# A change to a kernel

A Trainium2 kernel in raw Bass. Each change is traced through the code before it is run; then its result is given, and at the end why.

## The inputs

The reference program's inputs, by name, type and shape:

~~~text
x: float32 [8, 256, 512]
ctx_2048: float32 [8, 256, 512]
L0_attn_Wq: float32 [2048, 512]
L0_attn_bq: float32 [2048]
L0_attn_Wk: float32 [512, 512]
L0_attn_bk: float32 [512]
L0_attn_Wv: float32 [512, 512]
L0_attn_bv: float32 [512]
L0_attn_Wo: float32 [512, 2048]
L0_xattn_ssm_kernel: float32 [32, 512]
L0_xattn_D: float32 [32]
L0_ffn_gate_w: float32 [1408, 512]
L0_ffn_up_w: float32 [1408, 512]
L0_ffn_down_w: float32 [512, 1408]
L0_ffn_gate_s: float32 [1408]
L0_ffn_up_s: float32 [1408]
L0_ffn_down_s: float32 [512]
L1_attn_Wqkv: float32 [512, 1536]
L1_attn_q_ln_scale: float32 [512]
L1_attn_k_ln_scale: float32 [512]
L1_attn_out_W: float32 [512, 512]
L1_xattn_gamma: float32 []
L1_ffn_Wr: float32 [512, 8]
L1_ffn_br: float32 [8]
L1_ffn_Wd: float32 [8, 512, 16]
L1_ffn_bd: float32 [8, 16]
L1_ffn_Wu: float32 [8, 16, 512]
L1_ffn_bu: float32 [8, 512]
~~~

## The kernel

This version passes the check below. Parts that the changes do not touch are left out, as marked.

~~~python
from contextlib import ExitStack
import concourse.bass as bass
from concourse import mybir
P = 128
B, S, D = 8, 256, 512
T = S // P
KT = D // P
EPS = 1e-5
RING = 3 * 2 * D
F32 = mybir.dt.float32
F32R = mybir.dt.float32r
ALU = mybir.AluOpType
ACT = mybir.ActivationFunctionType
AX = mybir.AxisListType
class Core:
    def __init__(self, nc, ctx):
        self.nc = nc
        self.sems = []
        self.x0 = ctx.enter_context(nc.sbuf_tensor("x0", [P, T, D], F32))
# ... lines 20 to 46 left out
class Split:
# ... lines 48 to 52 left out
    def load(self, sp, start=0, end=None):
# ... lines 54 to 56 left out
    def round_hi(self, act, start, end):
        for n in range(start, end):
            act.wait_ge(self.loaded[n % self.depth], 16 * (n // self.depth + 1))
            act.activation(self.pieces[n][1], self.buf(n), ACT.Copy).then_inc(self.hi_done, 1)
# ... lines 61 to 64 left out
class Ahead:
    def __init__(self, core, name, src, weights=(), size=RING, depth=None):
        self.core, self.src, self.weights, self.size, self.depth = core, src, weights, size, depth or RING // size
        self.x_loaded = core.nc.alloc_semaphore(name=f"{name}_x_loaded0")
        self.loaded = [core.nc.alloc_semaphore(name=f"{name}_w_loaded{i}") for i in range(self.depth if weights else 0)]
# ... lines 70 to 80 left out
class Transposed:
    def __init__(self, core, ctx, name, src, ahead):
        nc = core.nc
        self.core, self.src = core, src
        sb = lambda n, s, dt: ctx.enter_context(nc.sbuf_tensor(f"{name}_{n}", s, dt))
# ... lines 86 to 90 left out
        self.turned = core.sem(f"{name}_x_turned")
# ... lines 92 to 107 left out
    def round_hi(self, act, b, u, halves=(0, 1)):
        for r in halves:
            act.wait_ge(self.turned, 2 * b + r + 1)
            act.activation(self.hi[u][:, 2 * r:2 * r + 2, :], self.bank[:], ACT.Copy).then_inc(self.hi_done, 1)
# ... lines 112 to 118 left out
class Norm:
    def __init__(self, core, ctx, name, dst):
        nc = core.nc
        self.core, self.dst = core, dst
        sb = lambda n, s: ctx.enter_context(nc.sbuf_tensor(f"{name}_{n}", s, F32))
        self.r = sb("r", [P, T, D])
        self.stats = sb("stats", [P, T, 6])
        self.mv = sb("mv", [P, T, 2])
        self.rstd = sb("rstd", [P, T])
        self.added = core.sem(f"{name}_added")
        self.stats_done = core.sem(f"{name}_stats_done")
        self.stats_seen = core.sem(f"{name}_stats_seen")
        self.mv_done = core.sem(f"{name}_mv_done")
        self.eps_added = core.sem(f"{name}_eps_added")
        self.rstd_done = core.sem(f"{name}_rstd_done")
        self.y_done = core.sem(f"{name}_y_done")
# ... lines 135 to 143 left out
    def power(self, pool, b):
        pool.wait_ge(self.mv_done, T * b + T)
        wait_from(pool, self.y_done, T * b)
        pool.tensor_tensor(self.rstd[:], self.mv[:, :, 1], self.core.eps[:], ALU.add).then_inc(self.eps_added, 1)
        pool.wait_ge(self.eps_added, b + 1)
        pool.tensor_tensor(self.rstd[:], self.rstd[:], self.core.minus_half[:], ALU.pow).then_inc(self.rstd_done, 1)
    def apply(self, dve, b, r=None):
        r = r or self.r
        dve.wait_ge(self.rstd_done, b + 1)
        for t in range(T):
            dve.tensor_scalar(r[:, t, :], r[:, t, :], self.mv[:, t, 0:1], self.rstd[:, t:t + 1],
                              ALU.subtract, ALU.mult).then_inc(self.y_done, 1)
    def wait_stored(self, eng, b):
        wait_from(eng, self.stored, 16 * b)
    def store(self, sp, b, row=None, r=None):
        sp.wait_ge(self.y_done, T * b + T)
        sp.dma_start(rows(self.dst, b if row is None else row), (r or self.r)[:]).then_inc(self.stored, 16)
# ... lines 161 to 184 left out
def l0_keys_values(core, ahead, after, kv, x, bk, bv):
    nc = core.nc
    with ExitStack() as ctx:
        sb = lambda n, s, dt=F32: ctx.enter_context(nc.sbuf_tensor(n, s, dt))
        pb = lambda n, s: ctx.enter_context(nc.psum_tensor(n, s, F32))
        W = KVH * HD
# ... lines 191 to 199 left out
        v_ps = [pb(f"v_ps{t}", [P, W]) for t in range(T)]
# ... lines 201 to 304 left out
def l0_attention(core, ahead, after, kv, x, y, bq):
    nc = core.nc
    NP = H0 // 2
    with ExitStack() as ctx:
        sb = lambda n, s, dt=F32: ctx.enter_context(nc.sbuf_tensor(n, s, dt))
        pb = lambda n, s: ctx.enter_context(nc.psum_tensor(n, s, F32))
# ... lines 311 to 329 left out
        def steps(b, first):
            for p in range(NP):
                yield p, ([(b, p - 1)] if p else [] if first else [(b - 1, NP - 1)]), \
                    ([(b, p - 2)] if p >= 2 else [] if first else [(b - 1, NP - 2 + p)])
        with nc.Block() as block:
# ... lines 335 to 357 left out
            def _(act):
                xt.round_hi(act, 0, 0)
                split.round_hi(act, 0, 2)
                def scale(b, p):
# ... lines 362 to 364 left out
                    for t in range(T):
                        for h in range(2):
                            act.activation(at[:, t, h * HD:(h + 1) * HD], a_ps[t][:, h, 0:HD], ACT.Copy,
                                           scale=rn[:, t, h:h + 1]).then_inc(at_done, 1)
# ... lines 369 to 524 left out
def pad_kernels(core, kernel, dskip, padded):
    nc = core.nc
    with nc.sbuf_tensor("kpad", [HC, PAD + D], F32) as kpad, nc.sbuf_tensor("dcol", [HC, 1], F32) as dcol:
        zeroed, loaded, added, stored = (core.sem(f"kpad_{n}") for n in ("zeroed", "loaded", "added", "stored"))
# ... lines 529 to 556 left out
def l0_mixer(core, ahead, after, x, y, ctx_rev, padded, gs, us, ds):
    nc = core.nc
    with ExitStack() as ctx:
        sb = lambda n, s, dt=F32: ctx.enter_context(nc.sbuf_tensor(n, s, dt))
        pb = lambda n, s: ctx.enter_context(nc.psum_tensor(n, s, F32))
# ... lines 562 to 584 left out
        d_ps = [pb(f"d_ps{t}", [P, D]) for t in range(T)]
# ... lines 586 to 598 left out
        gu_mm, sg_done, hm_done, hh_done, hl_done, d_mm, d_scaled, added = (s(n) for n in (
# ... lines 600 to 625 left out
        with nc.Block() as block:
            @block.sync
            def _(sp):
                def windows(h):
                    row = padded[h:h + 1, 1:1 + D]
# ... lines 631 to 641 left out
                def context(p):
                    if p > 2:
                        sp.wait_ge(c_turned, p)
                    sp.dma_start(crow[:], pair_rows(ctx_rev, p)).then_inc(c_loaded, 16)
                def store(m):
                    sp.wait_ge(y3_done, T * m + T)
                    for t in range(T):
                        sp.dma_start(pair_rows(y, T * m + t), xb[m % 3][:, t, :]).then_inc(stored[m % 3], 16)
# ... lines 650 to 789 left out
            def _(dve):
# ... lines 791 to 799 left out
                def sums(h):
# ... lines 801 to 860 left out
                def apply(m):
                    dve.wait_ge(rstd3_done, m + 1)
                    r = xb[m % 3]
                    for t in range(T):
                        dve.tensor_scalar(r[:, t, :], r[:, t, :], mv3[:, t, 0:1], rstd3[:, t:t + 1],
                                          ALU.subtract, ALU.mult).then_inc(y3_done, 1)
# ... lines 867 to 897 left out
            def _(pe):
# ... lines 899 to 906 left out
                def turn_c(p):
                    pe.wait_ge(*((ahead.x_loaded, 32) if p < 2 else (c_loaded, 16 * (p - 1))))
                    src = core.x0[:, p, :] if p < 2 else crow[:]
# ... lines 910 to 994 left out
NG, GH = 4, 4
# ... lines 996 to 1000 left out
def l1_attention(core, ahead, after, x, y, q_scale, k_scale):
    nc = core.nc
    with ExitStack() as ctx:
        sb = lambda n, s, dt=F32: ctx.enter_context(nc.sbuf_tensor(n, s, dt))
        pb = lambda n, s: ctx.enter_context(nc.psum_tensor(n, s, F32))
# ... lines 1006 to 1020 left out
        mv = sb("qk_mv", [P, T, 2, 2])
        rstd = sb("qk_rstd", [P, T, 2])
# ... lines 1023 to 1030 left out
        sums = [sb(f"sums{i}", [P, T, GH]) for i in range(2)]
# ... lines 1032 to 1038 left out
        v_ps = pb("v_out_ps", [P, S])
# ... lines 1040 to 1049 left out
        st_done, mv_done, ve_done, rstd_done = (s(n) for n in ("st_done", "mv_done", "ve_done", "rstd_done"))
        rq_done, kn_done, q_turned, k_turned = s("rq_done"), s("kn_done"), s("q_turned"), s("k_turned")
        q_copied, k_copied = s("q_copied"), s("k_copied")
        s_mm, masked = s("s_mm"), s("masked")
        mx_done, nb_done, e_done, rs_done, pn_done = (s(n) for n in (
            "mx_done", "nb_done", "e_done", "rs_done", "pn_done"))
        pt_mm, pa_copied, pd_copied = s("pt_mm"), s("pa_copied"), s("pd_copied")
        pv_mm, oh_done, ol_done = (s(n) for n in ("pv_mm", "oh_done", "ol_done"))
        def steps():
            for b in range(B):
                for g in range(NG):
                    yield b, b % 2, g, NG * b + g
# ... lines 1062 to 1073 left out
        with nc.Block() as block:
            @block.sync
            def _(sp):
                def load(b):
                    sp.dma_start(xb[b % 2][:], rows(x, b)).then_inc(x_loaded[b % 2], 16)
                def residual(b):
                    sp.dma_start(norm.r[:], rows(x, b)).then_inc(xr_loaded, 16)
# ... lines 1081 to 1101 left out
            def _(pool):
# ... lines 1103 to 1125 left out
                def normalise(n, t):
                    tile = p[n % 3][:, :, part[t]]
                    pool.wait_ge(rs_done, T * n + t + 1)
                    r = rs[n % 2][:, t, :].unsqueeze(2).to_broadcast([P, GH, P + t * P])
                    pool.tensor_tensor(tile, tile, r, ALU.mult).then_inc(pn_done, 1)
# ... lines 1131 to 1144 left out
            def _(act):
# ... lines 1146 to 1162 left out
                def exps(b, u, n, t):
                    i = n % 2
                    act.wait_ge(nb_done, T * n + t + 1)
                    for h in range(GH):
                        act.activation(p[n % 3][:, h, part[t]], p[n % 3][:, h, part[t]], ACT.Exp, bias=nb[i][:, t, h:h + 1],
                                       scale=rq[u][:, t:t + 1], accum_out=sums[i][:, t, h:h + 1]).then_inc(e_done, 1)
# ... lines 1169 to 1218 left out
            def _(dve):
                def lo_x(b, r):
                    dve.wait_ge(xh_done, 2 * b + r + 1)
                    turned = lambda tile: tile[b % 2][:, 2 * r:2 * r + 2, :].rearrange("p k (t n) -> p (k t) n", t=T)
                    dve.tensor_tensor(turned(xl), x_bank(b, r), turned(xh), ALU.subtract).then_inc(xl_done, 1)
                def centre(b, t, i):
                    n, out, row = T * b + t, (qn, kn)[i][t], (qs_row, ks_row)[i]
# ... lines 1226 to 1257 left out
                def reciprocals(n, t):
                    dve.wait_ge(e_done, 8 * n + 4 * (t + 1))
                    if n >= 2:
                        dve.wait_ge(pn_done, T * (n - 2) + t + 1)
                    dve.reciprocal(rs[n % 2][:, t, :], sums[n % 2][:, t, :]).then_inc(rs_done, 1)
                def copy_pt(n):
                    dve.wait_ge(pt_mm, 3 * n + 3)
                    if n >= 2:
                        dve.wait_ge(pv_mm, n - 1)
                    dve.tensor_copy(pT[n % 2][:, :, 2 * P:3 * P], p_bank_of[2]).then_inc(pd_copied, 1)
                def lo_out(n):
                    b, g = divmod(n, NG)
                    dve.wait_ge(oh_done, n + 1)
                    dve.tensor_tensor(ol[b % 2][:, g, :], v_ps[:], oh[b % 2][:, g, :], ALU.subtract).then_inc(ol_done, 1)
                def residual(b, t):
                    if t == 0:
                        dve.wait_ge(xr_loaded, 16 * b + 16)
                    dve.wait_ge(o_mm, T * b + t + 1)
                    dve.tensor_tensor(norm.r[:, t, :], p_ps[t][:], norm.r[:, t, :], ALU.add).then_inc(p_free[t], 1)
# ... lines 1277 to 1336 left out
            def _(pe):
# ... lines 1338 to 1389 left out
                def scores(b, u, g, n):
# ... lines 1391 to 1404 left out
                    last.then_inc(s_mm, 1)
# ... lines 1406 to 1416 left out
                def values(n):
# ... lines 1418 to 1431 left out
                    last.then_inc(pv_mm, 1)
# ... lines 1433 to 1477 left out
HX, CX = S // 32, 32
HT = P // CX
XSCALE = CX ** -0.5
NQ = D // P
STEPS = T * NQ * HT // 2
UNITS = 2 * STEPS
LEAD = 11
NPT = 12
# ... lines 1486 to 1492 stand in the diff
        pb = lambda n, s: ctx.enter_context(nc.psum_tensor(n, s, F32))
        xs = [core.x0, sb("e_x1", [P, T, D])]
        xr = [sb(f"e_xr{u}", [P, T, D]) for u in range(2)]
        cs = [ahead.buf(0), sb("e_c1", [P, T, D])]
        xh = [sb(f"e_xh{u}", [P, T, D], F32R) for u in range(2)]
        ch = [sb(f"e_ch{u}", [P, T, D], F32R) for u in range(2)]
        xl, cl = sb("e_xl", [P, T, D], F32R), sb("e_cl", [P, T, D], F32R)
        qs = [sb(f"qs{u}", [P, T, HT, D], F32R) for u in range(2)]
        ks = [sb(f"ks{u}", [P, T, HT, D], F32R) for u in range(2)]
        vt = [sb(f"e_vt{u}", [P, LB, S]) for u in range(2)]
        nbx = [sb(f"e_nbx{i}", [P, NQ, P]) for i in range(2)]
# ... lines 1504 to 1511 stand in the diff
        st5, mv5, rstd5 = sb("e_st", [P, T, 6]), sb("e_mv", [P, T, 2]), sb("e_rstd", [P, T])
        st6, mv6, rstd6 = sb("f_st", [P, T, 6]), sb("f_mv", [P, T, 2]), sb("f_rstd", [P, T])
        wrd = sb("wrd", [P, KT, E + E * R])
        wu, bup = sb("f_wu", [P, D]), sb("f_bu", [P, D])
        bias = sb("f_bias", [P, 1, E + E * R])
# ... lines 1517 to 1532 left out
        v_ps, d_ps = pb("e_v_ps", [P, D]), pb("e_d_ps", [P, D])
        s = lambda n: core.sem("e_" + n)
        x_loaded, c_loaded, g_loaded = [ahead.x_loaded, s("x1")], [ahead.loaded[0], s("c1")], s("g_loaded")
        r_loaded, stored = [s("r_loaded0"), s("r_loaded1")], s("stored")
        set_up, scale_set, x_scaled = s("set_up"), s("scale_set"), s("x_scaled")
# ... lines 1538 to 1545 stand in the diff
        f = lambda n: core.sem("f_" + n)
        w_loaded, up_loaded, prepared, zeroed = f("w_loaded"), f("up_loaded"), f("prepared"), f("zeroed")
        x_turned, xT_done, h_mm, shifted, gate_exp = f("x_turned"), f("xT_done"), f("h_mm"), f("shifted"), f("gate_exp")
        hw_done, h_turned, hT_done, o_mm = f("hw_done"), f("h_turned"), f("hT_done"), f("o_mm")
        lh_done, largest_done = f("lh_done"), f("largest_done")
        den_done, gates_done, carried = f("den_done"), f("gates_done"), f("carried")
        top_done, index_done, chosen_done = f("top_done"), f("index_done"), f("chosen_done")
        tsum_done, share_done, pick_done, w_done = f("tsum_done"), f("share_done"), f("pick_done"), f("w_done")
# ... lines 1554 to 1580 stand in the diff
                place[use] = len(place)
        def slot(kind, n):
            return a_ps[place[kind, n] % 2]
        def unit(u):
            b, rest = divmod(u, UNITS)
            t, rest = divmod(rest, UNITS // 2)
            return b, t, rest // HT, rest % HT
        def pair(n):
            b, rest = divmod(n, STEPS)
            t, rest = divmod(rest, STEPS // 2)
# ... lines 1591 to 1593 left out
        def take_lo(eng, b, n):
            hi, done, lo, src, mine = ((xh, xh_done, xl, xs, xl_done) if n == "xl" else (ch, ch_done, cl, cs, cl_done))
            eng.wait_ge(done, b + 1)
            if b:
                for j in range(HT):
                    eng.wait_ge(stacked[j], 16 * 6 * b)
            eng.tensor_tensor(lo[:], src[b % 2][:], hi[b % 2][:], ALU.subtract).then_inc(mine, 1)
        with nc.Block() as block:
            @block.sync
            def _(sp):
                def load(b):
                    sp.dma_start(cs[b % 2][:], rows(ctx_in, b)).then_inc(c_loaded[b % 2], 16)
                    sp.dma_start(xs[b % 2][:], rows(x, b)).then_inc(x_loaded[b % 2], 16)
                def stack(b):
                    sp.wait_ge(xl_done, b + 1)
                    sp.wait_ge(cl_done, b + 1)
                    if b >= 2:
                        sp.wait_ge(s_mm, UNITS * (b - 1))
                    for j in range(HT):
                        for dst, plan in ((qs, (xh[b % 2], xl, xh[b % 2])), (ks, (ch[b % 2], ch[b % 2], cl))):
                            for r, src in enumerate(plan):
                                sp.dma_start(dst[b % 2][r * CX:(r + 1) * CX, :, j, :].bitcast(F32),
                                             src[j * CX:(j + 1) * CX, :, :].bitcast(F32)).then_inc(stacked[j], 16)
                def residual(b):
                    if b >= 2:
                        sp.wait_ge(added5, T * (b - 1))
                    sp.dma_start(xr[b % 2][:], rows(x, b)).then_inc(r_loaded[b % 2], 16)
# ... lines 1621 to 1626 stand in the diff
                    sp.wait_ge(xl_done, b - 1)
                    load(b)
                load(1)
                sp.dma_start(gcol[:], gamma.partition_broadcast(P)).then_inc(g_loaded, 16)
                stack(0)
                next_load(2)
                residual(0)
                with nc.allow_non_contiguous_dma(reason="rows of 8 router weights, once"):
                    sp.dma_start(wrd[:, :, 0:E], wr.rearrange("(k p) n -> p k n", p=P)).then_inc(w_loaded, 16)
                sp.dma_start(wrd[:, :, E:], wdn.rearrange("(k p) n -> p k n", p=P)).then_inc(w_loaded, 16)
                sp.dma_start(bias[:, 0, 0:E], br.partition_broadcast(P)).then_inc(w_loaded, 16)
                sp.dma_start(bias[:, 0, E:], bd.partition_broadcast(P)).then_inc(w_loaded, 16)
# ... lines 1639 to 1654 stand in the diff
                def scale_x(b):
                    in_buffer(pool, x_loaded, b)
                    pool.tensor_tensor(xs[b % 2][:], xs[b % 2][:], scale[:].unsqueeze(2).to_broadcast([P, T, D]), ALU.mult)\
# ... lines 1658 to 1679 stand in the diff
                pool.memset(w[:], 0.0).then_inc(prepared, 1)
# ... lines 1681 to 1701 stand in the diff
                    done, src, dst = (xh_done, xs, xh) if n == "xh" else (ch_done, cs, ch)
                    if n == "xh":
                        act.wait_ge(x_scaled, b + 1)
                    else:
                        in_buffer(act, c_loaded, b)
                    if b >= 2:
                        act.wait_ge(a_mm, STEPS * (b - 1))
                        for j in range(HT):
                            act.wait_ge(stacked[j], 16 * 6 * (b - 1))
                    act.activation(dst[b % 2][:], src[b % 2][:], ACT.Copy).then_inc(done, 1)
                def context(b):
                    act.wait_ge(c_turned, b + 1)
                    if b >= 2:
                        act.wait_ge(pv_mm, T * NQ * (b - 1))
                    act.activation(vt[b % 2][:].rearrange("p k s -> p (k s)"),
                                   slot("context", b)[:].rearrange("p r n -> p (r n)"), ACT.Copy).then_inc(vt_done, 1)
                def round_largest(n):
                    act.wait_ge(n_turned, n + 1)
# ... lines 1720 to 1738 stand in the diff
                        act.wait_ge(h_mm, b)
                    act.activation(xT[:].rearrange("p k s -> p (k s)"),
                                   slot("x", b)[:].rearrange("p r n -> p (r n)"), ACT.Copy).then_inc(xT_done, 1)
# ... lines 1742 to 1746 left out
                def hidden(b):
# ... lines 1748 to 1750 left out
                    bank = slot("turned", b)
                    act.activation(hwT[:], bank[:, 0, 0:S], ACT.Copy).then_inc(hT_done, 1)
                    act.activation(wT[:], bank[:, 0, S:2 * S], ACT.Copy).then_inc(hT_done, 1)
# ... lines 1754 to 1778 stand in the diff
                def maxima(n):
                    b, t, q, jj = pair(n)
                    half = n // (STEPS // 2)
                    dve.wait_ge(a_mm, n + 1)
                    if half >= 2:
# ... lines 1784 to 1799 stand in the diff
                        dve.bn_stats(st[:, t, :], rr[b % 2][:, t, :]).then_inc(st_done, 1)
# ... lines 1801 to 1811 stand in the diff
                        dve.wait_ge(hw_done, T * b)
                    h_ps = slot("hidden", b)[:, 0, 0:T * (E + E * R)].rearrange("p (t n) -> p t n", t=T)
                    dve.tensor_tensor(lh[:], h_ps, bias[:].to_broadcast([P, T, E + E * R]), ALU.add).then_inc(lh_done, 1)
# ... lines 1815 to 1817 left out
                    dve.tensor_tensor(lh[:, :, 0:E], lh[:, :, 0:E], largest[:].unsqueeze(2).to_broadcast([P, T, E]),
                                      ALU.subtract).then_inc(shifted, 1)
                def gate(b):
                    dve.wait_ge(gate_exp, b + 1)
                    dve.tensor_reduce(den[:], ex[:], AX.X, ALU.add).then_inc(den_done, 1)
                    dve.wait_ge(den_done, 2 * b + 1)
                    dve.reciprocal(rden[:], den[:]).then_inc(den_done, 1)
                    dve.wait_ge(den_done, 2 * b + 2)
                    dve.tensor_tensor(gates[:], ex[:], rden[:].unsqueeze(2).to_broadcast([P, T, E]),
                                      ALU.mult).then_inc(gates_done, 1)
                def choose(b):
# ... lines 1829 to 1836 left out
                    dve.tensor_tensor(tsum[:], top[:, :, 0], top[:, :, 1], ALU.add).then_inc(tsum_done, 1)
                def picks(b):
# ... lines 1839 to 1841 left out
                    dve.reciprocal(tsum[:], tsum[:]).then_inc(tsum_done, 1)
# ... lines 1843 to 1847 left out
                    dve.tensor_tensor(share[:], top[:, :, 0:TOPK], tsum[:].unsqueeze(2).to_broadcast([P, T, TOPK]),
                                      ALU.mult).then_inc(share_done, 1)
                def weigh(b):
                    dve.wait_ge(pick_done, 2 * b + 1)
                    dve.wait_ge(share_done, b + 1)
                    dve.tensor_tensor(pick[:], pick[:], share[:].unsqueeze(3).to_broadcast([P, T, TOPK, E]),
                                      ALU.mult).then_inc(pick_done, 1)
# ... lines 1855 to 1857 left out
                    dve.tensor_tensor(w[:, :, 0:E], pick[:, :, 0, :], pick[:, :, 1, :], ALU.add).then_inc(w_done, 1)
                    dve.wait_ge(w_done, b + 1)
                    for t in range(T):
                        dve.scalar_tensor_tensor(hw[:, t, :].rearrange("p (e r) -> p e r", r=R),
                                                 lh[:, t, E:].rearrange("p (e r) -> p e r", r=R), 0.0,
                                                 w[:, t, 0:E].unsqueeze(2).to_broadcast([P, E, R]),
                                                 ALU.max, ALU.mult).then_inc(hw_done, 1)
                def add_experts(b):
                    dve.wait_ge(o_mm, b + 1)
                    dve.tensor_tensor(rr[b % 2][:], slot("out", b)[:], rr[b % 2][:], ALU.add).then_inc(added6, 1)
                for u in range(2):
                    dve.memset(ks[u][KX - 1:KX, :, :, :].bitcast(F32), 1.0).then_inc(set_up, 1)
                take_lo(dve, 0, "cl")
                take_lo(dve, 0, "xl")
# ... lines 1872 to 1880 stand in the diff
                    if b == 0 and step == 0:
# ... lines 1882 to 1901 stand in the diff
            def _(pe):
                read = [None, None]
                def take(kind, n, *freed):
                    i = place[kind, n] % 2
# ... lines 1906 to 1909 left out
                def turn_context(b):
                    in_buffer(pe, c_loaded, b)
                    bank = take("context", b, vt_done, b + 1)
                    for k in range(LB):
                        for t in range(T):
                            last = pe.transpose(bank[:, k // 2, (k % 2 * T + t) * P:(k % 2 * T + t + 1) * P],
                                                cs[b % 2][:, t, k * P:(k + 1) * P], core.ident[:])
                    last.then_inc(c_turned, 1)
                def rough_scores(n):
                    b, t, q, jj = pair(n)
                    if t == q == jj == 0:
                        pe.wait_ge(xh_done, b + 1)
                        pe.wait_ge(ch_done, b + 1)
                    bank = take("pair", n, nb_done, n + 1)
                    for i in range(2):
                        j = 2 * jj + i
                        d = slice(j * CX, (j + 1) * CX)
                        last = pe.matmul(bank[:, i, :], xh[b % 2][d, t, q * P:(q + 1) * P], ch[b % 2][d, t, :],
                                         start=True, stop=True, skip_group_check=True, tile_position=(j * CX, 0))
                    last.then_inc(a_mm, 1)
                def turn_largest(n):
                    pe.wait_ge(nb_done, STEPS // 2 * (n + 1))
                    bank = take("largest", n, nbr_done, n + 1)
                    for q in range(NQ):
                        last = pe.transpose(bank[:, 0, q * P:(q + 1) * P], nbx[n % 2][:, q, :], core.ident[:])
                    last.then_inc(n_turned, 1)
                def scores(u):
                    b, t, k, j = unit(u)
                    if k == 0:
                        pe.wait_ge(stacked[j], 16 * 6 * (b + 1))
                        pe.wait_ge(biased, 16 * HT * (T * b + t + 1))
                    if u >= 2:
                        pe.wait_ge(e_done, u - 1)
                    pe.matmul(s_ps[u % 2][:], ks[b % 2][0:KX, t, j, k * P:(k + 1) * P], qs[b % 2][0:KX, t, j, :],
                              start=True, stop=True).then_inc(s_mm, 1)
                def values(n):
# ... lines 1946 to 1952 stand in the diff
                        e = t * P + j * CX
                        pe.matmul(v_ps[j * CX:(j + 1) * CX, :], vt[b % 2][:, k, e:e + CX], pT[(HT * n + j) % NPT][:],
                                  start=(k == 0), stop=(k == NQ - 1), skip_group_check=True, tile_position=(0, j * CX))
                    for j in range(HT):
                        last = pe.matmul(d_ps[j * CX:(j + 1) * CX, :], ones[:], pT[(HT * n + j) % NPT][:],
                                         start=(k == 0), stop=(k == NQ - 1), skip_group_check=True,
                                         tile_position=(0, j * CX))
                    last.then_inc(pv_mm, 1)
                def turn_x(b):
                    pe.wait_ge(y5_done, T * b + T)
                    bank = take("x", b, xT_done, b + 1)
                    for k in range(KT):
                        for t in range(T):
                            last = pe.transpose(bank[:, k // 2, (k % 2 * T + t) * P:(k % 2 * T + t + 1) * P],
                                                rr[b % 2][:, t, k * P:(k + 1) * P], core.ident[:])
# ... lines 1968 to 1978 left out
                def turn_hidden(b):
                    pe.wait_ge(hw_done, T * b + T)
                    bank = take("turned", b, hT_done, 2 * b + 2)
                    for t in range(T):
                        pe.transpose(bank[:, 0, t * P:(t + 1) * P], hw[:, t, :], core.ident[:])
                        last = pe.transpose(bank[:, 0, S + t * P:S + (t + 1) * P], w[:, t, :], core.ident[:])
                    last.then_inc(h_turned, 1)
                def out(b):
# ... lines 1987 to 1989 left out
                    for t in range(T):
                        pe.matmul(bank[:, t, :], hwT[:, t * P:(t + 1) * P], wu[:], start=True, stop=False)
                        last = pe.matmul(bank[:, t, :], wT[:, t * P:(t + 1) * P], bup[:], start=False, stop=True)
# ... lines 1993 to 1998 stand in the diff
                    if g == 1:
# ... lines 2000 to 2024 stand in the diff
        to_mixer = MixerAhead(core, "b", ctx_rev, ffn_weights(gateT, upT, downT), D, 3)
        to_causal = Ahead(core, "d", between[2], qkvo_weights(wqkv, wout), 2 * D)
        to_cross = Ahead(core, "e", between[3], [rows(ctx, 0)], 2 * D)
        constants(core, to_kv)
        pad_kernels(core, ssm_kernel, d_skip, padded)
        with nc.sbuf_tensor("kv", [P, B, KVH, HD + 1], F32) as kv:
            l0_keys_values(core, to_kv, to_attention, kv, x, bk, bv)
            l0_attention(core, to_attention, to_mixer, kv, x, between[0], bq)
        core.clear()
# ... lines 2034 to 2040 stand in the diff
           L1_xattn_gamma, L1_ffn_Wr, L1_ffn_br, L1_ffn_Wd, L1_ffn_bd, L1_ffn_Wu, L1_ffn_bu):
    import numpy as np
# ... lines 2043 to 2046 left out
    def turned(a):
        return np.asarray(a).T
    def columns(a):
        return np.asarray(a).reshape(-1, P).T
    context = tokens(ctx_2048)
    laid_out = {
        "x": tokens(x), "ctx": context,
        "ctx_rev": context.reshape(B * S, D // P, P)[:, :, ::-1].reshape(B * S, D),
        "wqT": turned(L0_attn_Wq), "bq": columns(L0_attn_bq), "wkT": turned(L0_attn_Wk), "bk": L0_attn_bk,
        "wvT": turned(L0_attn_Wv), "bv": L0_attn_bv, "woT": turned(L0_attn_Wo),
        "ssm_kernel": L0_xattn_ssm_kernel, "d_skip": np.asarray(L0_xattn_D).reshape(HC, 1),
        "gateT": turned(L0_ffn_gate_w), "upT": turned(L0_ffn_up_w), "downT": turned(L0_ffn_down_w),
# ... lines 2059 to 2072 left out
~~~

## The check

Each version is built for the chip and then run in the instruction-level simulator with its race detector on. The run must end, and the outputs must be finite and agree with the reference within bounds. A version can fail by a data race, a semaphore race, a deadlock, NaN or inf, wrong values, a read of memory that it has not written, or a refusal by the build. The simulator fills memory that was never written with NaN and refuses most reads of bytes that still belong to an earlier tile.

## Change 1, to the kernel above

~~~diff
--- before.py
+++ after.py
@@ -1486,7 +1486,7 @@
 KX = 3 * CX + 1
 E, R, TOPK = 8, 16, 2
 BONUS = 3.0 * (1.0 - min(1 / 1250, 1.0))
-def l1_cross_and_experts(core, ahead, x, ctx_in, y, gamma, wr, br, wdn, bd, wup, bu):
+def l1_cross_and_experts(core, ahead, x, ctx_in, y, sums, gamma, wr, br, wdn, bd, wup, bu):
     nc = core.nc
     with ExitStack() as ctx:
         sb = lambda n, s, dt=F32: ctx.enter_context(nc.sbuf_tensor(n, s, dt))
@@ -1504,8 +1504,12 @@
         nbr = [sb(f"e_nbr{i}", [P, D], F32R) for i in range(2)]
         pT = [sb(f"e_pT{i}", [P, D]) for i in range(NPT)]
         ones = sb("e_ones", [P, CX])
-        rec = sb("e_rec", [P, D])
-        rb = [sb(f"e_rb{i}", [P, D]) for i in range(2)]
+        dsb = [sb(f"e_dsb{i}", [P, D]) for i in range(2)]
+        vsb = [sb(f"e_vsb{i}", [P, D]) for i in range(2)]
+        rcol = [sb(f"e_rcol{i}", [P, HT * D // P]) for i in range(2)]
+        rec = [sb(f"e_rec{i}", [P, D]) for i in range(2)]
+        minus = sb("e_minus", [P, T])
+        nm5, nm6 = sb("e_nm", [P, T]), sb("f_nm", [P, T])
         gcol = sb("e_gamma", [P, 1])
         scale = sb("e_scale", [P, T])
         rr = [sb(f"e_r{u}", [P, T, D]) for u in range(2)]
@@ -1538,8 +1542,10 @@
         xh_done, xl_done, ch_done, cl_done = s("xh_done"), s("xl_done"), s("ch_done"), s("cl_done")
         stacked = [s(f"stacked{j}") for j in range(HT)]
         a_mm, nb_done, n_turned, nbr_done, biased = s("a_mm"), s("nb_done"), s("n_turned"), s("nbr_done"), s("biased")
-        s_mm, e_done, pv_mm, rec_done, o_scaled, added5 = (s(n) for n in (
-            "s_mm", "e_done", "pv_mm", "rec_done", "o_scaled", "added"))
+        s_mm, e_done, pv_mm, o_read, added5 = (s(n) for n in ("s_mm", "e_done", "pv_mm", "o_read", "added"))
+        laid, kept, spread = ([s(f"{n}{i}") for i in range(2)] for n in ("laid", "kept", "spread"))
+        inverted, scaled = s("inverted"), s("scaled")
+        nm5_done, nm6_done = s("nm5_done"), s("nm6_done")
         c_turned, vt_done = s("c_turned"), s("vt_done")
         st5_done, mv5_done, ve5_done, rstd5_done, y5_done = (s(n) for n in (
             "st_done", "mv_done", "ve_done", "rstd_done", "y_done"))
@@ -1554,27 +1560,28 @@
         st6_done, mv6_done, ve6_done, rstd6_done, y6_done, added6 = (f(n) for n in (
             "st_done", "mv_done", "ve_done", "rstd_done", "y_done", "added"))
         PAIRS_IN_ALL = STEPS * B
+        LAST = T * B - 1
         def steps():
             for b in range(-1, B + 2):
                 for step in range(STEPS):
                     g = STEPS * b + step
-                    if -LEAD <= g <= STEPS * (B + 1) + 5:
+                    if -LEAD <= g <= STEPS * (B + 1) + 6:
                         yield b, step, g
         def slot_uses(b, step, g):
-            if step == 1 and 0 <= b - 2 < B:
+            if 0 <= g + LEAD < PAIRS_IN_ALL:
+                yield "pair", g + LEAD
+            if step == 0 and 0 <= b - 2 < B:
+                yield "turned", b - 2
+            if step == 2 and 0 <= b - 2 < B:
                 yield "out", b - 2
-            if step == 3 and 0 < b + 1 < B:
-                yield "context", b + 1
             if step in (5, 13) and 0 <= 2 * b + 1 + step // 8 < 2 * B:
                 yield "largest", 2 * b + 1 + step // 8
-            if step == 8 and 0 <= b - 1 < B:
+            if step == 7 and 0 < b + 1 < B:
+                yield "context", b + 1
+            if step == 10 and 0 <= b - 1 < B:
                 yield "x", b - 1
-            if step == 10 and 0 <= b - 1 < B:
+            if step == 12 and 0 <= b - 1 < B:
                 yield "hidden", b - 1
-            if step == 15 and 0 <= b - 1 < B:
-                yield "turned", b - 1
-            if 0 <= g + LEAD < PAIRS_IN_ALL:
-                yield "pair", g + LEAD
         place = {("context", 0): 0}
         for at in steps():
             for use in slot_uses(*at):
@@ -1621,6 +1628,33 @@
                 def store(b):
                     sp.wait_ge(y6_done, T * b + T)
                     sp.dma_start(rows(y, b), rr[b % 2][:]).then_inc(stored, 16)
+                def place_largest(n):
+                    b, t = divmod(n, T)
+                    sp.wait_ge(nbr_done, n + 1)
+                    if b >= 2:
+                        sp.wait_ge(s_mm, UNITS * (b - 2) + UNITS // 2 * (t + 1))
+                    for j in range(HT):
+                        sp.dma_start(qs[b % 2][KX - 1:KX, t, j, :].bitcast(F32),
+                                     nbr[n % 2][j * CX:j * CX + 1, :].bitcast(F32)).then_inc(biased, 16)
+                def lay_sums(n):
+                    sp.wait_ge(o_read, 2 * n + 1)
+                    if n >= 2:
+                        sp.wait_ge(kept[n % 2], 16 * (n // 2))
+                    for j in range(HT):
+                        row = dsb[n % 2][j * CX:j * CX + 1, :]
+                        sp.dma_start(rcol[n % 2][j * CX:(j + 1) * CX, :],
+                                     bass.AP(tensor=row.tensor, offset=row.offset,
+                                             ap=[list(row.ap[0]), [D // CX, CX], [1, D // CX]])).then_inc(laid[n % 2], 16)
+                def keep_inverses(n):
+                    sp.wait_ge(inverted, n + 1)
+                    sp.dma_start(sums[n].rearrange("j (p c) -> (j p) c", p=CX), rcol[n % 2][:]).then_inc(kept[n % 2], 16)
+                def spread_inverses(n):
+                    sp.wait_ge(kept[n % 2], 16 * (n // 2 + 1))
+                    if n >= 2:
+                        sp.wait_ge(scaled, n - 1)
+                    src = sums[n]
+                    sp.dma_start(rec[n % 2][:], bass.AP(tensor=src.tensor, offset=src.offset,
+                                                        ap=[[D, HT], [0, CX], [1, D]])).then_inc(spread[n % 2], 16)
                 def next_load(b):
                     sp.wait_ge(c_turned, b - 1)
                     sp.wait_ge(cl_done, b - 1)
@@ -1639,16 +1673,23 @@
                 sp.dma_start(wu[:], wup).then_inc(up_loaded, 16)
                 sp.wait_ge(zeroed, 1)
                 sp.dma_start(bup[0:E, :], bu).then_inc(up_loaded, 16)
-                for b in range(B):
-                    if b + 1 < B:
+                for b, step, g in steps():
+                    if step == 0 and 0 < b + 1 < B:
                         stack(b + 1)
+                    if step in (2, 10) and 0 <= 2 * b - 1 + step // 8 < LAST:
+                        lay_sums(2 * b - 1 + step // 8)
+                    if step in (4, 12) and 0 <= 2 * b - 1 + step // 8 < LAST:
+                        keep_inverses(2 * b - 1 + step // 8)
+                    if step in (5, 13) and 0 <= 2 * b - 1 + step // 8 < LAST:
+                        spread_inverses(2 * b - 1 + step // 8)
+                    if step in (6, 14) and 0 <= 2 * b + 1 + step // 8 < 2 * B:
+                        place_largest(2 * b + 1 + step // 8)
+                    if step == 6 and 0 <= b - 2 < B:
+                        store(b - 2)
+                    if step == 8 and 0 < b + 1 < B:
                         residual(b + 1)
-                    if b + 3 < B:
+                    if step == 8 and 0 <= b and b + 3 < B:
                         next_load(b + 3)
-                    if b >= 2:
-                        store(b - 2)
-                store(B - 2)
-                store(B - 1)
                 sp.wait_ge(stored, 16 * B)
             @block.gpsimd
             def _(pool):
@@ -1658,22 +1699,33 @@
                         .then_inc(x_scaled, 1)
                 def residual(b, t):
                     n = T * b + t
-                    pool.wait_ge(o_scaled, n + 1)
+                    pool.wait_ge(o_read, 2 * n + 2)
+                    if n == LAST:
+                        pool.wait_ge(inverted, n + 1)
+                    else:
+                        pool.wait_ge(spread[n % 2], 16 * (n // 2 + 1))
+                    pool.tensor_tensor(vsb[n % 2][:], vsb[n % 2][:], rec[n % 2][:], ALU.mult).then_inc(scaled, 1)
+                    pool.wait_ge(scaled, n + 1)
                     if t == 0:
                         in_buffer(pool, r_loaded, b)
                         if b >= 2:
                             pool.wait_ge(stored, 16 * (b - 1))
-                    pool.tensor_tensor(rr[b % 2][:, t, :], xr[b % 2][:, t, :], rb[n % 2][:], ALU.add).then_inc(added5, 1)
-                def power(b, mv, mv_done, y_done, rstd, ve_done, rstd_done):
+                    pool.tensor_tensor(rr[b % 2][:, t, :], xr[b % 2][:, t, :], vsb[n % 2][:], ALU.add).then_inc(added5, 1)
+                def power(b, mv, mv_done, y_done, rstd, ve_done, rstd_done, nm, nm_done):
                     pool.wait_ge(mv_done, T * b + T)
                     if b:
                         pool.wait_ge(y_done, T * b)
                     pool.tensor_tensor(rstd[:], mv[:, :, 1], core.eps[:], ALU.add).then_inc(ve_done, 1)
+                    pool.tensor_tensor(nm[:], mv[:, :, 0], minus[:], ALU.mult).then_inc(nm_done, 1)
                     pool.wait_ge(ve_done, b + 1)
                     pool.tensor_tensor(rstd[:], rstd[:], core.minus_half[:], ALU.pow).then_inc(rstd_done, 1)
+                    pool.wait_ge(rstd_done, b + 1)
+                    pool.wait_ge(nm_done, 2 * b + 1)
+                    pool.tensor_tensor(nm[:], nm[:], rstd[:], ALU.mult).then_inc(nm_done, 1)
                 pool.memset(scale[:], XSCALE).then_inc(scale_set, 1)
                 pool.wait_ge(scale_set, 1)
                 scale_x(0)
+                pool.memset(minus[:], -1.0).then_inc(scale_set, 1)
                 for i in range(2):
                     pool.memset(nbx[i][:], 0.0).then_inc(set_up, 1)
                 pool.memset(ones[:], 1.0).then_inc(set_up, 1)
@@ -1681,21 +1733,22 @@
                 pool.memset(bup[:], 0.0).then_inc(zeroed, 1)
                 pool.iota(numbers[:, 0, 0, :], pattern=[[1, E]], base=0, channel_multiplier=0,
                           allow_small_or_imprecise_dtypes=True).then_inc(prepared, 1)
+                pool.wait_ge(scale_set, 2)
                 for b, step, g in steps():
-                    if step == 3 and 0 <= b - 2 < B:
-                        power(b - 2, mv6, mv6_done, y6_done, rstd6, ve6_done, rstd6_done)
-                    if step == 3 and 0 <= b - 1 < B:
+                    if step == 4 and 0 <= b - 2 < B:
+                        power(b - 2, mv6, mv6_done, y6_done, rstd6, ve6_done, rstd6_done, nm6, nm6_done)
+                    if step == 6 and 0 <= b - 1 < B:
                         residual(b - 1, 1)
-                    if step == 6 and 0 <= b - 1 < B:
-                        power(b - 1, mv5, mv5_done, y5_done, rstd5, ve5_done, rstd5_done)
                     if step == 6 and b + 2 < B:
                         scale_x(b + 2)
+                    if step == 8 and 0 <= b - 1 < B:
+                        power(b - 1, mv5, mv5_done, y5_done, rstd5, ve5_done, rstd5_done, nm5, nm5_done)
                     if step == 10 and b + 2 < B:
                         take_lo(pool, b + 2, "cl")
-                    if step == 11 and 0 <= b < B:
-                        residual(b, 0)
                     if step == 12 and b + 2 < B:
                         take_lo(pool, b + 2, "xl")
+                    if step == 14 and 0 <= b < B:
+                        residual(b, 0)
             @block.scalar
             def _(act):
                 def round_hi(b, n):
@@ -1720,19 +1773,24 @@
                     if n >= 2:
                         act.wait_ge(biased, 16 * HT * (n - 1))
                     act.activation(nbr[n % 2][:], slot("largest", n)[:, 0, :], ACT.Copy).then_inc(nbr_done, 1)
-                def place_largest(n):
-                    b, t = divmod(n, T)
-                    act.wait_ge(nbr_done, n + 1)
-                    if b >= 2:
-                        act.wait_ge(s_mm, UNITS * (b - 2) + UNITS // 2 * (t + 1))
-                    for j in range(HT):
-                        act.dma_start(qs[b % 2][KX - 1:KX, t, j, :].bitcast(F32),
-                                      nbr[n % 2][j * CX:j * CX + 1, :].bitcast(F32)).then_inc(biased, 16)
                 def exps(u):
                     act.wait_ge(s_mm, u + 1)
                     if u >= NPT:
                         act.wait_ge(pv_mm, (u - NPT) // HT + 1)
                     act.activation(pT[u % NPT][:], s_ps[u % 2][:], ACT.Exp).then_inc(e_done, 1)
+                def read_out(n):
+                    act.wait_ge(pv_mm, NQ * (n + 1))
+                    if n >= 2:
+                        act.wait_ge(laid[n % 2], 16 * HT * (n // 2))
+                    act.activation(dsb[n % 2][:], d_ps[:], ACT.Copy).then_inc(o_read, 1)
+                    if n >= 2:
+                        act.wait_ge(added5, n - 1)
+                    act.activation(vsb[n % 2][:], v_ps[:], ACT.Copy, scale=gcol[:]).then_inc(o_read, 1)
+                def apply(b, nm, nm_done, rstd, y_done):
+                    act.wait_ge(nm_done, 2 * b + 2)
+                    for t in range(T):
+                        r = rr[b % 2][:, t, :]
+                        act.activation(r, r, ACT.Identity, bias=nm[:, t:t + 1], scale=rstd[:, t:t + 1]).then_inc(y_done, 1)
                 def turned(b):
                     act.wait_ge(x_turned, b + 1)
                     if b:
@@ -1754,25 +1812,30 @@
                 round_hi(0, "ch")
                 round_hi(0, "xh")
                 context(0)
+                act.wait_ge(g_loaded, 16)
                 for b, step, g in steps():
                     if step == 1 and 0 <= b - 2 < B:
                         hidden(b - 2)
-                    if step in (6, 14) and 0 <= 2 * b + 1 + step // 8 < 2 * B:
-                        place_largest(2 * b + 1 + step // 8)
+                    if step == 11 and 0 <= b - 1 < B:
+                        turned(b - 1)
                     if 0 <= g < PAIRS_IN_ALL:
                         exps(2 * g)
                         exps(2 * g + 1)
-                    if step == 4 and 0 < b + 1 < B:
-                        context(b + 1)
+                    if step in (2, 10) and 0 <= 2 * b - 1 + step // 8 < 2 * B:
+                        read_out(2 * b - 1 + step // 8)
+                    if step == 5 and 0 <= b - 2 < B:
+                        apply(b - 2, nm6, nm6_done, rstd6, y6_done)
                     if step in (5, 13) and 0 <= 2 * b + 1 + step // 8 < 2 * B:
                         round_largest(2 * b + 1 + step // 8)
+                    if step == 7 and 0 < b + 1 < B:
+                        context(b + 1)
+                    if step == 8 and b + 2 < B:
+                        round_hi(b + 2, "ch")
                     if step == 9 and 0 <= b - 1 < B:
-                        turned(b - 1)
-                    if step == 9 and b + 2 < B:
-                        round_hi(b + 2, "ch")
-                    if step == 11 and b + 2 < B:
+                        apply(b - 1, nm5, nm5_done, rstd5, y5_done)
+                    if step == 10 and b + 2 < B:
                         round_hi(b + 2, "xh")
-                    if step == 12 and 0 <= b - 1 < B:
+                    if step == 13 and 0 <= b - 1 < B:
                         exponential(b - 1)
             @block.vector
             def _(dve):
@@ -1784,16 +1847,14 @@
                         dve.wait_ge(n_turned, half - 1)
                     heads = nbx[half % 2][:, q, :].rearrange("p (j c) -> p j c", c=CX)[:, 2 * jj:2 * jj + 2, 0]
                     dve.tensor_reduce(heads, slot("pair", n)[:], AX.X, ALU.max, negate=True).then_inc(nb_done, 1)
-                def normalise(n):
-                    dve.wait_ge(pv_mm, NQ * (n + 1))
-                    if n:
-                        dve.wait_ge(o_scaled, n)
-                    dve.reciprocal(rec[:], d_ps[:]).then_inc(rec_done, 1)
-                    dve.wait_ge(rec_done, n + 1)
-                    if n >= 2:
-                        dve.wait_ge(added5, n - 1)
-                    dve.scalar_tensor_tensor(rb[n % 2][:], v_ps[:], gcol[:, 0:1], rec[:], ALU.mult, ALU.mult)\
-                       .then_inc(o_scaled, 1)
+                def invert(n):
+                    if n == LAST:
+                        dve.wait_ge(o_read, 2 * n + 1)
+                        dve.wait_ge(scaled, n - 1)
+                        dve.reciprocal(rec[n % 2][:], dsb[n % 2][:]).then_inc(inverted, 1)
+                    else:
+                        dve.wait_ge(laid[n % 2], 16 * HT * (n // 2 + 1))
+                        dve.reciprocal(rcol[n % 2][:], rcol[n % 2][:]).then_inc(inverted, 1)
                 def statistics(b, added, count, st, st_done, mv, mv_done):
                     dve.wait_ge(added, count)
                     for t in range(T):
@@ -1801,11 +1862,6 @@
                     dve.wait_ge(st_done, T * b + T)
                     for t in range(T):
                         dve.bn_aggr(mv[:, t, :], st[:, t, :]).then_inc(mv_done, 1)
-                def apply(b, mv, rstd, rstd_done, y_done):
-                    dve.wait_ge(rstd_done, b + 1)
-                    for t in range(T):
-                        r = rr[b % 2][:, t, :]
-                        dve.tensor_scalar(r, r, mv[:, t, 0:1], rstd[:, t:t + 1], ALU.subtract, ALU.mult).then_inc(y_done, 1)
                 def shift(b):
                     dve.wait_ge(h_mm, b + 1)
                     if b:
@@ -1872,9 +1928,9 @@
                 dve.wait_ge(set_up, 5)
                 dve.wait_ge(g_loaded, 16)
                 for b, step, g in steps():
-                    if step == 2 and 0 <= b - 2 < B:
+                    if step == 3 and 0 <= b - 2 < B:
                         add_experts(b - 2)
-                    if step == 11 and 0 <= b - 1 < B:
+                    if step == 13 and 0 <= b - 1 < B:
                         shift(b - 1)
                     if 0 <= g + LEAD < PAIRS_IN_ALL:
                         maxima(g + LEAD)
@@ -1882,20 +1938,16 @@
                         dve.wait_ge(w_loaded, 64)
                         dve.tensor_scalar(bias[:, 0, 0:E], bias[:, 0, 0:E], BONUS, None, ALU.add).then_inc(prepared, 1)
                         dve.wait_ge(prepared, 3)
-                    if step in (2, 10) and 0 <= 2 * b - 1 + step // 8 < 2 * B:
-                        normalise(2 * b - 1 + step // 8)
-                    if step == 2 and 0 <= b - 2 < B:
+                    if step == 3 and 0 <= b - 2 < B:
                         statistics(b - 2, added6, b - 1, st6, st6_done, mv6, mv6_done)
-                    if step == 4 and 0 <= b - 2 < B:
-                        apply(b - 2, mv6, rstd6, rstd6_done, y6_done)
-                    if step == 5 and 0 <= b - 1 < B:
+                    if step in (3, 11) and 0 <= 2 * b - 1 + step // 8 < 2 * B:
+                        invert(2 * b - 1 + step // 8)
+                    if step == 8 and 0 <= b - 1 < B:
                         statistics(b - 1, added5, T * b, st5, st5_done, mv5, mv5_done)
-                    if step == 7 and 0 <= b - 1 < B:
-                        apply(b - 1, mv5, rstd5, rstd5_done, y5_done)
-                    if step == 13 and 0 <= b - 1 < B:
+                    if step == 14 and 0 <= b - 1 < B:
                         gate(b - 1)
                         choose(b - 1)
-                    if step == 14 and 0 <= b - 1 < B:
+                    if step == 15 and 0 <= b - 1 < B:
                         picks(b - 1)
                         weigh(b - 1)
             @block.tensor
@@ -1946,7 +1998,7 @@
                     b, t, k, _ = unit(HT * n)
                     pe.wait_ge(e_done, HT * (n + 1))
                     if k == 0 and n:
-                        pe.wait_ge(o_scaled, T * b + t)
+                        pe.wait_ge(o_read, 2 * (T * b + t))
                     if k == 0 and t == 0:
                         pe.wait_ge(vt_done, b + 1)
                     for j in range(HT):
@@ -1993,6 +2045,8 @@
                     last.then_inc(o_mm, 1)
                 turn_context(0)
                 for b, step, g in steps():
+                    if 0 <= g + LEAD < PAIRS_IN_ALL:
+                        rough_scores(g + LEAD)
                     if 0 <= g < PAIRS_IN_ALL:
                         scores(2 * g)
                         scores(2 * g + 1)
@@ -2000,25 +2054,24 @@
                         pe.wait_ge(set_up, 5)
                     if g % 2 and 0 <= (g - 3) // 2 < T * NQ * B:
                         values((g - 3) // 2)
-                    if step == 1 and 0 <= b - 2 < B:
+                    if step == 0 and 0 <= b - 2 < B:
+                        turn_hidden(b - 2)
+                    if step == 2 and 0 <= b - 2 < B:
                         out(b - 2)
-                    if step == 3 and 0 < b + 1 < B:
-                        turn_context(b + 1)
                     if step in (5, 13) and 0 <= 2 * b + 1 + step // 8 < 2 * B:
                         turn_largest(2 * b + 1 + step // 8)
-                    if step == 8 and 0 <= b - 1 < B:
+                    if step == 7 and 0 < b + 1 < B:
+                        turn_context(b + 1)
+                    if step == 10 and 0 <= b - 1 < B:
                         turn_x(b - 1)
-                    if step == 10 and 0 <= b - 1 < B:
+                    if step == 12 and 0 <= b - 1 < B:
                         project(b - 1)
-                    if step == 15 and 0 <= b - 1 < B:
-                        turn_hidden(b - 1)
-                    if 0 <= g + LEAD < PAIRS_IN_ALL:
-                        rough_scores(g + LEAD)
 def decoder(nc, x, ctx, ctx_rev, wqT, bq, wkT, bk, wvT, bv, woT, ssm_kernel, d_skip, gateT, upT, downT, gate_s,
             up_s, down_s, wqkv, q_scale, k_scale, wout, gamma, wr, br, wdn, bd, wup, bu, out):
     with ExitStack() as stack:
         core = Core(nc, stack)
         between = [nc.dram_tensor(f"x_after_{i}", (B * S, D), F32, kind="Internal").ap() for i in range(1, 5)]
+        sums = nc.dram_tensor("cross_sums", (T * B, HT, D), F32, kind="Internal").ap()
         padded = nc.dram_tensor("padded_kernels", (HC, PAD + D), F32, kind="Internal").ap()
         to_kv = Ahead(core, "a1", x, kv_weights(wkT, wvT), 2 * D)
         to_attention = Ahead(core, "a2", x, qo_weights(wqT, woT), 2 * D)
@@ -2034,7 +2087,7 @@
         l0_mixer(core, to_mixer, to_causal, between[0], between[2], ctx_rev, padded, gate_s, up_s, down_s)
         core.clear()
         l1_attention(core, to_causal, to_cross, between[2], between[3], q_scale, k_scale)
-        l1_cross_and_experts(core, to_cross, between[3], ctx, out, gamma, wr, br, wdn, bd, wup, bu)
+        l1_cross_and_experts(core, to_cross, between[3], ctx, out, sums, gamma, wr, br, wdn, bd, wup, bu)
 def kernel(x, ctx_2048, L0_attn_Wq, L0_attn_bq, L0_attn_Wk, L0_attn_bk, L0_attn_Wv, L0_attn_bv, L0_attn_Wo,
            L0_xattn_ssm_kernel, L0_xattn_D, L0_ffn_gate_w, L0_ffn_up_w, L0_ffn_down_w, L0_ffn_gate_s,
            L0_ffn_up_s, L0_ffn_down_s, L1_attn_Wqkv, L1_attn_q_ln_scale, L1_attn_k_ln_scale, L1_attn_out_W,
~~~

### Trace

1. Hunks in order.
 - Signature: adds `sums`.
 - Buffers: drops one `rec` and the `rb` pair; adds pairs `dsb`, `vsb`, `rcol`, `rec`, plus `minus`, `nm5`, `nm6`.
 - Semaphores: `rec_done`, `o_scaled` go; `o_read`, `laid`, `kept`, `spread`, `inverted`, `scaled`, `nm5_done`, `nm6_done` come.
 - `steps`/`slot_uses`: one more step, new order of `a_ps` uses.
 - SP: `place_largest` moves here; `lay_sums`, `keep_inverses`, `spread_inverses` are new; its loop follows `steps()`.
 - Pool: `residual` multiplies then adds; `power` also makes `nm`.
 - ACT: `read_out` and `apply` are new.
 - DVE: `normalise` becomes `invert`; `apply` leaves.
 - PE: `rough_scores` moves first; other uses move.
 - Caller: DRAM `cross_sums` of (16, 4, 512).

2. Constants: T=2, HT=4, CX=32, NQ=4, STEPS=16, UNITS=32, LAST=15. Space: removed 6 KiB per partition, added about 12.2 KiB, so growth is about 6 KiB. The visible buffers of this phase make roughly 171 KiB; `core.x0` and a ring of 12 KiB add about 16. Lines 1517 to 1532 and the rest of Core are left out, so no exact total can be formed; nothing visible exceeds the roughly 208 KiB.

3. Do bank places match PE order? `slot_uses` yields pair, turned (0), out (2), largest (5, 13), context (7), x (10), hidden (12). PE runs `rough_scores`, then `turn_hidden`, `out`, `turn_largest`, `turn_context`, `turn_x`, `project` at those steps. The order agrees.

4. Can a bank wait form a cycle? Step 0: P0 in bank a, turned in b; P1 in a; P2 in b needs `hT_done`, and ACT runs `hidden` at step 1 before its exps. `out` takes a; P4 needs `added6`, which DVE issues at step 3 before `maxima`. At 5, the largest tile in b is freed for P7 by ACT step 5. Context at 7 is freed for P9 by ACT step 7. The x tile of step 10 is freed for P12 by `turned` at step 11, ahead of the exps. The hidden tile of step 12 is freed for `turn_largest` at 13 by `shift`, placed before `maxima`. Every release lies at an earlier point. The body of `take` is partly left out.

5. Sums chain, n=2b-1. `values(8b-1)` runs at g=16b+1, giving `pv_mm` 8b. `read_out(2b-1)` waits `NQ * (n + 1)` = 8b at step 2. PE's next group, `values(8b)` at 16b+3, waits `o_read` 2(2b) = 4b, and `read_out(2b-1)` ends at 2n+2 = 4b. Thus both `d_ps` and `v_ps` are read before `start` overwrites them. Since `normalise` is gone, no DVE access to those banks remains.

6. Trip n=2: `read_out(2)` waits `laid[0]` ≥ 64; `lay_sums(0)` sends four DMAs of 16, so 64. `vsb[0]` waits `added5` ≥ 1, meaning residual 0 has finished. `lay_sums(2)` waits `kept[0]` ≥ 16, so `rcol[0]` has gone to DRAM. `spread_inverses(2)` waits `scaled` ≥ 1, so `rec[0]` has been read. All reuse is ordered.

7. Could shared DMA counts be ambiguous? A wait on `laid` is for the full 64(n//2+1), and the next lay on that parity follows `kept`, which follows `inverted`, which follows that wait. `kept` and `spread` are serial per parity in the same manner. The Trainium skill's DMA page says only the full count means that data landed; every wait here asks for that.

8. Last trip n=15. It is excluded from SP by `< LAST`. `invert(15)` waits `o_read` 31 and `scaled` 14; residual 13 has then read `rec[1]`. It writes `rec[1]` from `dsb[1]`, raising `inverted` from 15 to 16; Pool waits `n + 1` = 16. The earlier `laid[1]` wait is 64·7, met by n=1,3,…,13. Closed.

9. Layout: the stationary `ones` is 32 columns, so all 32 rows of block j in `d_ps` are equal; row 32j suffices. `rcol` row 32j+p holds elements 16p to 16p+15. `sums[n].rearrange("j (p c) -> (j p) c", p=CX)` puts them back, and the zero-step source gives rec row 32j+i the row j. Values are right. The source `[list(row.ap[0]), [16, 32], [1, 16]]` stays in one row of 512 and takes its partition from dim 0, as the skill's DMA page requires. The (1,32,16) to (32,16) and (4,32,512) to (128,512) shapes have equal element counts; how the builder matches them is not printed, a residual risk.

10. `biased` moved from ACT to SP. Can placements n and n+1 overlap and satisfy PE's wait early? `place_largest(2b+2)` at step 14 waits `nbr_done`, from ACT step 13 after the exps of g=16b+13. Those waited on `s_mm` of PE scores, which follow PE's wait on `biased` for 2b+1 at g=16b+8. For n=2b+1, step 5 exps follow the wait at g=16b. So placements are separated, the first too (n=1 follows scores 0).

11. SP in program order. Step 0 `stack(b+1)` needs `xl_done` b+2 from Pool step 12 of b-1 and `s_mm` 32b from PE 16b-1. Step 4 needs DVE step 3; step 6 needs ACT step 5; step 8 `residual(b+1)` needs `added5` 2b from Pool step 6, itself fed by SP step 5; `next_load(b+3)` needs `c_turned` b+2 from PE step 7. PE step 8 needs `biased` from SP step 6. No backward edge. At b=-1, only place 0 occurs, at step 14.

12. Norm path. Layer 5: SP 5, Pool 6, DVE 8, Pool 8, ACT 9, PE 10. Layer 6: PE 0, ACT 1, PE 2, DVE 3, Pool 4, ACT 5, SP 6. Each is available in order. The tail reaches g=150, which is b=9 step 6, so `store(7)` runs and `stored` gets 128.

13. `nm`: `minus` is set by memset and guarded by `scale_set` 2. The product waits `rstd_done` b+1 and `nm_done` 2b+1; ACT waits 2b+2. Overwrite waits `y_done` T*b. Result r·rstd − mean·rstd matches the old formula. The per-partition bias and scale operands are legal on ScalarE.

14. Is `mv6` rewritten while Pool reads it? `statistics` for the next batch does not wait on Pool directly. However DVE's step 8 waits `added5` 2b, made by Pool step 6 after `power` at step 4 completed its self-waits. That closes it. For `mv5`, `added5` of the next batch comes after `power` in Pool order.

15. `rr`: Pool writes after `stored`; DVE statistics end before ACT's in-place write through `mv_done` and `nm_done`; PE reads after `y5_done`; `add_experts` follows `o_mm`. `gcol` is read by ACT after `act.wait_ge(g_loaded, 16)`. GpSimd touches only SBUF.

16. Prefetch: `round_hi(b+2)` at 8 and 10 needs loads from SP step 8 of b-1 and `x_scaled` from Pool step 6; `a_mm` 16(b+1) is reached at g=16b+4. Pool's `take_lo` at 10 and 12 needs `stacked` 96(b+2), issued at step 0. `context(b+1)` needs `pv_mm` 8b, reached at 16b+1.

17. No fault is found. The riskiest new access is the round trip through `sums` into `rec`, closed by `sp.wait_ge(kept[n % 2], 16 * (n // 2 + 1))` and Pool's wait on `spread`. Doubt left: builder acceptance of the reshaped DMAs and the unseen space. The forecast is a pass.

Verdict before the run: it passes the check (chance of passing: 83 in 100).

### Result

The version passed the check. It also gave the right result on a Trainium2 chip.

## Why change 1 passed

A near version failed with a semaphore race:

~~~text
SemaphoreRace: SP (I-17992) increments semaphore 195:e_spread from 16 to 32 and is not ordered after Pool (I-18441)'s wait for it >= 16, which can be met by SP (I-17951) (incremented it to 16) and also by this update: on hardware the wait may pass after either.
~~~

From that version to this one (the hunks that bear on the fault; 2 others are left out):

~~~diff
--- before.py
+++ after.py
@@ -1544,5 +1544,6 @@
         a_mm, nb_done, n_turned, nbr_done, biased = s("a_mm"), s("nb_done"), s("n_turned"), s("nbr_done"), s("biased")
         s_mm, e_done, pv_mm, o_read, added5 = (s(n) for n in ("s_mm", "e_done", "pv_mm", "o_read", "added"))
-        laid, inverted, kept, spread, scaled = s("laid"), s("inverted"), s("kept"), s("spread"), s("scaled")
+        laid, kept, spread = ([s(f"{n}{i}") for i in range(2)] for n in ("laid", "kept", "spread"))
+        inverted, scaled = s("inverted"), s("scaled")
         nm5_done, nm6_done = s("nm5_done"), s("nm6_done")
         c_turned, vt_done = s("c_turned"), s("vt_done")
@@ -1639,20 +1640,20 @@
                     sp.wait_ge(o_read, 2 * n + 1)
                     if n >= 2:
-                        sp.wait_ge(kept, 16 * (n - 1))
+                        sp.wait_ge(kept[n % 2], 16 * (n // 2))
                     for j in range(HT):
                         row = dsb[n % 2][j * CX:j * CX + 1, :]
                         sp.dma_start(rcol[n % 2][j * CX:(j + 1) * CX, :],
                                      bass.AP(tensor=row.tensor, offset=row.offset,
-                                             ap=[list(row.ap[0]), [D // CX, CX], [1, D // CX]])).then_inc(laid, 16)
+                                             ap=[list(row.ap[0]), [D // CX, CX], [1, D // CX]])).then_inc(laid[n % 2], 16)
                 def keep_inverses(n):
                     sp.wait_ge(inverted, n + 1)
-                    sp.dma_start(sums[n].rearrange("j (p c) -> (j p) c", p=CX), rcol[n % 2][:]).then_inc(kept, 16)
+                    sp.dma_start(sums[n].rearrange("j (p c) -> (j p) c", p=CX), rcol[n % 2][:]).then_inc(kept[n % 2], 16)
                 def spread_inverses(n):
-                    sp.wait_ge(kept, 16 * (n + 1))
+                    sp.wait_ge(kept[n % 2], 16 * (n // 2 + 1))
                     if n >= 2:
                         sp.wait_ge(scaled, n - 1)
                     src = sums[n]
                     sp.dma_start(rec[n % 2][:], bass.AP(tensor=src.tensor, offset=src.offset,
-                                                        ap=[[D, HT], [0, CX], [1, D]])).then_inc(spread, 16)
+                                                        ap=[[D, HT], [0, CX], [1, D]])).then_inc(spread[n % 2], 16)
                 def next_load(b):
                     sp.wait_ge(c_turned, b - 1)
@@ -1703,5 +1704,5 @@
                         pool.wait_ge(inverted, n + 1)
                     else:
-                        pool.wait_ge(spread, 16 * (n + 1))
+                        pool.wait_ge(spread[n % 2], 16 * (n // 2 + 1))
                     pool.tensor_tensor(vsb[n % 2][:], vsb[n % 2][:], rec[n % 2][:], ALU.mult).then_inc(scaled, 1)
                     pool.wait_ge(scaled, n + 1)
~~~

The easiest thing to break was the count of DMA completions. In the near version all trips shared one `spread`: Pool waited `16 * (n + 1)`, while `spread_inverses(1)` skipped the `if n >= 2` wait on `scaled`. Nothing placed its increment from 16 to 32 after Pool's wait for 16, or after the increments that this wait counts. That is the message's pair.

The rule comes from the message, and the Trainium skill's DMA page agrees: with two DMAs in flight on one semaphore, the later one's early engine completions can fill the earlier one's count. Pool could then read a `rec[0]` not fully landed (not run).

Here trips 0 and 1 use `spread[0]` and `spread[1]`. The next increment of `spread[0]` is trip 2, held by `sp.wait_ge(scaled, n - 1)` at 1; Pool raises `scaled` to 1 only after passing its wait on `spread[0]`.

`laid` is likewise ordered: `lay_sums(2)` waits `kept[0]` at 16, which follows `inverted` 1 and DVE's wait on `laid[0]` at 64, and `o_read` 5, which follows ACT's wait in `read_out(2)`. `kept` is raised and waited on by SP alone, trip by trip.

The trace in hindsight. The forecast was right. Step 7 decided it, with the link supplied by step 6, "`spread_inverses(2)` waits `scaled` ≥ 1". Step 7's "in the same manner" leaves out that `spread` is ordered through `scaled`. The order it gives for `laid` also makes ACT's wait safe, since the next lay follows the increments which that wait counted.

Step 4 is false in "the largest tile in b": with P0 in a, turned in b, out in a and P5 in b, the largest tile falls in a, where P7 is also placed. The release it names still comes earlier.

Steps 2 and 4 rested partly on left-out lines. The pass settles builder acceptance of the reshaped DMAs and the space.

To carry over. When successive DMAs raise one semaphore through a double buffer, check that each next increment is ordered after every engine's wait for the previous count, or after the increments which that wait counts, including trip 1, where an `if n >= 2` guard skips the ordering wait.
